# A change to a kernel

A Trainium2 kernel in raw Bass. Each change is traced through the code before it is run; then its result is given, and at the end why.

## The inputs

From the reference program:

~~~python
kernel_name = 'mk_adaln_d4_jaxref_r8_b0dc43'
~~~

The reference program's inputs, by name, type and shape:

~~~text
L0_attn_x: float32 [16, 256, 128]
L0_attn_w_qkv: float32 [128, 384]
L0_attn_w_out: float32 [128, 128]
L0_attn_bandha_gate: float32 [16, 8]
L0_ffn_gate_w: float32 [64, 128]
L0_ffn_gate_bias: float32 [64]
L0_ffn_w_gate: float32 [64, 128, 64]
L0_ffn_w_up: float32 [64, 128, 64]
L0_ffn_w_down: float32 [64, 64, 128]
L0_c: float32 [16, 128]
L0_wmod: float32 [128, 768]
L1_attn_Wq: float32 [128, 256]
L1_attn_Wk: float32 [128, 256]
L1_attn_Wv: float32 [128, 256]
L1_attn_Wo: float32 [256, 128]
L1_attn_lambda_q1: float32 [16, 8]
L1_attn_lambda_k1: float32 [16, 8]
L1_attn_lambda_q2: float32 [16, 8]
L1_attn_lambda_k2: float32 [16, 8]
L1_attn_rms_scale: float32 [16]
L1_ffn_Wfc_s: float32 [128, 512]
L1_ffn_bfc_s: float32 [512]
L1_ffn_Wproj_s: float32 [512, 128]
L1_ffn_bproj_s: float32 [128]
L1_ffn_Wr: float32 [128, 8]
L1_ffn_Wfc: float32 [8, 128, 512]
L1_ffn_bfc: float32 [8, 512]
L1_ffn_Wproj: float32 [8, 512, 128]
L1_ffn_bproj: float32 [8, 128]
L1_c: float32 [16, 128]
L1_wmod: float32 [128, 768]
L2_attn_Wq: float32 [128, 128]
L2_attn_bq: float32 [128]
L2_attn_Wk: float32 [8, 128]
L2_attn_Wv: float32 [8, 128]
L2_attn_bv: float32 [8]
L2_attn_Wo: float32 [128, 128]
L2_attn_bo: float32 [128]
L2_ffn_g1: float32 [128]
L2_ffn_g2: float32 [128]
L2_ffn_wq: float32 [128, 128]
L2_ffn_wk: float32 [128, 32]
L2_ffn_wv: float32 [128, 32]
L2_ffn_wo: float32 [128, 128]
L2_ffn_gate: float32 [128, 4]
L2_ffn_w1: float32 [4, 128, 384]
L2_ffn_w2: float32 [4, 384, 128]
L2_ffn_w3: float32 [4, 128, 384]
L2_c: float32 [16, 128]
L2_wmod: float32 [128, 768]
L3_attn_ln1_w: float32 [128]
L3_attn_ln1_b: float32 [128]
L3_attn_wq: float32 [128, 128]
L3_attn_bq: float32 [128]
L3_attn_wk: float32 [128, 128]
L3_attn_bk: float32 [128]
L3_attn_wv: float32 [128, 128]
L3_attn_bv: float32 [128]
L3_attn_wo: float32 [128, 128]
L3_attn_bo: float32 [128]
L3_attn_ln2_w: float32 [128]
L3_attn_ln2_b: float32 [128]
L3_attn_fc_w: float32 [128, 512]
L3_attn_fc_b: float32 [512]
L3_attn_proj_w: float32 [512, 128]
L3_attn_proj_b: float32 [128]
L3_ffn_w_router: float32 [8, 128]
L3_ffn_w1: float32 [8, 128, 176]
L3_ffn_w2: float32 [8, 176, 128]
L3_ffn_w3: float32 [8, 128, 176]
L3_c: float32 [16, 128]
L3_wmod: float32 [128, 768]
~~~

## The kernel

This version passes the check below. Parts that the changes do not touch are left out, as marked.

~~~python
from contextlib import ExitStack
import numpy as np
import concourse.bass as bass
from concourse import mybir
P = 128
F32 = mybir.dt.float32
BF16 = mybir.dt.bfloat16
ALU = mybir.AluOpType
ACT = mybir.ActivationFunctionType
AX = mybir.AxisListType.X
NB, T, D = 16, 256, 128
NTOK = NB * T
# ... lines 13 to 62 left out
        self.MOD = self.sb("MOD", [P, 4, 6, NB])
        self.HALF = self.sb("HALF", [P, 64])
        self.ONES = self.sb("ONES", [P, P])
        self.counts = {k: 0 for k in ("in", "act", "step", "run", "pos", "val", "t", "hi", "res", "mid", "lo", "z", "tm")}
        self.bank = [ctx.enter_context(nc.psum_tensor(f"bank{i}", [P, 512], F32)) for i in range(8)]
        self.ID = self.CST[:, C_ID:C_ID + P]
        self.MEAN = self.CST[:, C_MEAN:C_MEAN + P]
    def sb(self, name, shape, dt=F32, ctx=None):
        return (ctx or self.ctx).enter_context(self.nc.sbuf_tensor(name, shape, dt))
    def sem(self, name):
        if name not in self.sems:
            self.sems[name] = self.ctx.enter_context(self.nc.semaphore(name))
        return self.sems[name]
# ... lines 76 to 78 left out
    NG = NTOK // (G * P)
# ... lines 80 to 90 left out
        xv = x_in.rearrange("b (g p) d -> p (b g) d", p=P)
# ... lines 92 to 147 left out
    NG = NTOK // (G * P)
# ... lines 149 to 175 left out
        self.sem, self.base, self.per = sem, 0, 1
    def value(self, b, k=None):
        return b * self.per + (self.base + (self.per if k is None else k))
def after(eng, signal, b, k=None):
    value = signal.value(b, k)
    if not isinstance(value, int) or value > 0:
        eng.wait_ge(signal.sem, value)
def signals(c, **per):
    found = []
    for name, n in per.items():
        s = c.free.pop() if c.free else Signal(c.sem(name))
        s.per = n
        found.append(s)
    return found
def close(c, found, n=NB):
    for s in found:
        s.base += n * s.per
    c.free.extend(reversed(found))
def attention_phase(c, cfg):
    nc, bank = c.nc, c.bank
    NH, HK, HV, VW = cfg["NH"], cfg["HK"], cfg["HV"], cfg["VW"]
    causal, rope, diff = cfg["causal"], cfg.get("rope"), cfg.get("diff")
    centered, eps = cfg["centered"], cfg["eps"]
# ... lines 199 to 219 left out
    SRC, DST = cfg["src"], cfg["dst"]
    LEAD = cfg["lead"]
    with ExitStack() as ctx:
        sb = lambda name, shape, dt=F32: c.sb(cfg["name"] + name, shape, dt, ctx)
# ... lines 224 to 227 left out
        XC, SQ, XN = (sb(n, [P, T]) for n in ("XC", "SQ", "XN"))
        H = sb("H", [P, LEAD, T])
        VE, RS, DG = sb("VE", [P, 2]), sb("RS", [P, 2]), sb("DG", [P, 2, P])
# ... lines 231 to 248 left out
        COL = sb("COL", [P, 4])
# ... lines 250 to 259 left out
        w_in, zeroed, vx_ones, sg_ready, sgm_ready, gate_mm, gate_ready, ls_ready, le_ready, lam_ready = (
            c.sem(cfg["name"][0:2] + n) if n in ("w_in", "zeroed", "vx_ones") else c.sem(n)
            for n in ("w_in", "zeroed", "vx_ones", "sg_ready", "sgm_ready", "gate_mm", "gate_ready",
                      "ls_ready", "le_ready", "lam_ready"))
        rows_in, rows_ready = c.sem(cfg["name"][0:2] + "rows_in"), c.sem(cfg["name"][0:2] + "rows_ready")
        S = signals(c, mean_ready=int(centered), xc_ready=int(centered), sq_ready=1, var_ready=1, ve_ready=1, rs_ready=1, dg_ready=1, bc_ready=1,
                    xn_ready=1, h_ready=1, qk_ready=QK, qk_copied=QK, half_ready=int(bool(rope)), rope_ready=int(bool(rope)),
                    hi_ready=R, res_ready=R, mid_ready=R, lo_ready=R, high_sent=32, mid_sent=32, parts_sent=16 * 10, high_sent_1=32 * (R - 1), mid_sent_1=32 * (R - 1), parts_sent_1=16 * 8 * (R - 1),
                    v_ready=1, v_copied=1, s_ready=NH, s_used=NH, nmq_ready=4 * int(causal), mt_ready=2, mhi_ready=2, mlo_ready=2, go=2,
                    st_ready=NH, p_ready=NH, pv_done=NU, ct_ready=NS, t_ready=NS, rc_ready=NS, cx_ready=NS,
                    dif_ready=2 * NS * DF, csq_ready=DF, cm_ready=2 * DF, cr_ready=DF, cxn_ready=DF,
# ... lines 271 to 279 left out
        loads = [(WQ[:, :], cfg["wq"]), (WK[:, :], cfg["wk"]), (WV[:, :], cfg["wv"]),
                 (WO[:, :, :].rearrange("p r d -> p (r d)"), cfg["wo"])]
# ... lines 282 to 296 left out
        has = lambda stage, t: not isinstance(t, int) or 0 <= t + stage < NB
        tok = lambda b: slice(b * T, (b + 1) * T) if isinstance(b, int) else bass.ds(b * T, T)
        one = lambda b: slice(b, b + 1) if isinstance(b, int) else bass.ds(b, 1)
        LOOPED = (NB - 1 - LEAD) // LEAD * LEAD
        def steps(eng, step):
            for t in range(-LEAD, 1):
                step(t, t % LEAD)
            with eng.Fori(0, LOOPED // LEAD) as i:
                for k in range(1, LEAD + 1):
                    step(i * LEAD + k, k % LEAD)
            for t in range(LOOPED + 1, NB + 1):
                step(t, t % LEAD)
# ... lines 309 to 357 left out
            def step(t, m):
                if isinstance(t, int) and t <= 0 and has(LEAD - 1, t):
                    sp.wait_ge(zeroed, 2)
                    sp.wait_ge(rows_ready, 4 * (t + LEAD - 1) + 2)
                if has(LEAD - 1, t):
                    b, j = t + LEAD - 1, (m + LEAD - 1) % LEAD
                    for r in range(R):
                        after(sp, st_ready, b - LEAD)
                        heads = slice(16 * r, 16 * r + 16)
                        kheads = slice(16 * r, 16 * r + min(HK, 16))
                        group = lambda n: slice(HD * n, HD * n + HD)
                        first_q, first_k = (0, 2, 4), (0, 1, 3)
                        for a, ready, sent in ((0, hi_ready, high_sent[r]), (1, mid_ready, mid_sent[r]), (2, lo_ready, parts_sent[r])):
                            after(sp, ready, b, r + 1)
                            if r == a == 0:
                                for z in range(2):
                                    sp.dma_start(QH[MAX0 + z:MAX0 + z + 1, j, :, :], ZR[:, :]).then_inc(parts_sent[0].sem, 16)
                            sp.dma_start(QH[group(first_q[a]), j, heads, :], SPL[:, r, a, 0, :]).then_inc(sent.sem, 16)
                            sp.dma_start(KH[group(first_k[a]), j, kheads, :], SPL[0:KR, r, a, 1, :]).then_inc(sent.sem, 16)
                        for a, sent in ((0, high_sent[r]), (1, mid_sent[r])):
                            after(sp, sent, b)
                            for n, pair in enumerate(PAIRS):
                                if pair[0] == a and n != first_q[a]:
                                    sp.dma_start(QH[group(n), j, heads, :], QH[group(first_q[a]), j, heads, :]).then_inc(parts_sent[r].sem, 16)
                                if pair[1] == a and n != first_k[a]:
                                    sp.dma_start(KH[group(n), j, kheads, :], KH[group(first_k[a]), j, kheads, :]).then_inc(parts_sent[r].sem, 16)
# ... lines 384 to 644 left out
        def _(v):
            def fill(j, parts):
                if j == 0:
                    v.wait_ge(rows_in, 32)
                for part in parts:
                    rows = (slice(32, 64), slice(64, KROWS))[part // 2]
# ... lines 651 to 668 left out
            def turned(b, j, s):
# ... lines 670 to 676 left out
                scale = RC[:, :, :].unsqueeze(3).to_broadcast([P, 2, 4 * PK, VW])
# ... lines 678 to 696 left out
            def step(t, m):
                for h in range(NH):
# ... lines 699 to 759 left out
                    if has(-1, t):
# ... lines 761 to 772 left out
                        if h == L_TMP:
# ... lines 774 to 781 left out
                            v.tensor_tensor(DST[:, tok(b)], DST[:, tok(b)], TMP[:, :], ALU.add).then_inc(x_updated.sem, 1)
                    for g, a in ahead(h, L_HALF):
                        if has(a, t):
                            after(v, mhi_ready, t + a, g + 1)
                            v.tensor_tensor(M2[:, g, 1, :], bank[7][0:HG, 0:T], M2[:, g, 0, :], ALU.subtract).then_inc(mlo_ready.sem, 1)
# ... lines 787 to 793 left out
    close(c, S)
    for s in c.maxima_sent:
        s.base += NB * s.per
def tok(b, n=T):
    return slice(b * n, (b + 1) * n) if isinstance(b, int) else bass.ds(b * n, n)
def one(b):
    return slice(b, b + 1) if isinstance(b, int) else bass.ds(b, 1)
# ... lines 801 to 827 stand in the diff
            for dst, src in loads:
                sp.dma_start(dst, c.ins[src]).then_inc(w_in, 16)
            for dst, src, sem in prefetch:
# ... lines 831 to 938 stand in the diff
    N = NT_TILES
    G = 8
    with ExitStack() as ctx:
        sb = lambda nm, shape, dt=F32: c.sb(name + "c" + nm, shape, dt, ctx)
        PB, W = sb("PB", [P, N, E]), sb("W", [P, N, E])
        R1, R2, R3, R4 = (sb(f"R{k}", [P, N]) for k in range(4))
        GG = G if E == 64 else E
        KEY = sb("KEY", [P, N, GG])
        RK, SELG, CMP = sb("RK", [P, N, GG]), sb("SELG", [P, N, GG]), sb("CMP", [P, N, GG, GG])
# ... lines 948 to 962 left out
        loads = [(BIAS[:, :], "rbias")] if E == 64 else []
# ... lines 964 to 971 left out
        def _(act):
            if E == 64:
                nc.scalar.activation(PB[:, :, :], LG[:, :, :], ACT.Sigmoid).then_inc(r_act, 1)
# ... lines 975 to 977 left out
            for k in range(NK + 1):
                if k < NK:
# ... lines 980 to 986 left out
                    nc.scalar.copy(CB3[0:EP, pl, t], o).then_inc(r_hi, 1)
# ... lines 988 to 1106 left out
def experts_phase(c, cfg, NT, W1, W3, W2, CB3, CBF, w_in, nw):
    nc, bank, name = c.nc, c.bank, cfg["name"]
    NCH, sel, glu, fn = cfg["NCH"], cfg["sel"], cfg["glu"], cfg["fn"]
    F = 512
    NI = NTOK // F
    new = [s is not None and (m == 0 or sel[m - 1] != s) for m, s in enumerate(sel)]
    NBC = sum(new)
    kth = [sum(new[:m + 1]) - 1 for m in range(NCH)]
    gated = [s is not None for s in sel]
    NGT = sum(gated)
# ... lines 1117 to 1120 left out
    with ExitStack() as ctx:
        sb = lambda nm, shape, dt=F32: c.sb(name + "e" + nm, shape, dt, ctx)
        SG, HS, T1 = sb("SG", [P, 2, F]), sb("HS", [P, 4, F]), sb("T1", [P, F])
        SELB = sb("SELB", [P, max(NBC, 1), P], BF16)
        COL, FB, BPJ, TMP = sb("COL", [P, 1]), sb("FB", [P, NCH]), sb("BPJ", [8, P]), sb("TMP", [P, T])
# ... lines 1126 to 1131 left out
        S = signals(c, e_g=NCH, e_u=NCH * int(glu), e_act=NCH, e_bc=NBC, e_t1=NCH * int(glu), e_hs=NGT, e_dn=NCH,
                    e_y=int(CBF is not None), e_tmp=2 * int(bool(cfg.get("ybias") or cfg.get("plus"))), e_used=2)
# ... lines 1134 to 1139 left out
        def steps(eng, step):
            for i in range(2):
                step(i, i)
            with eng.Fori(0, (NI - 2) // 2) as k:
                for j in range(2):
                    step(k * 2 + (2 + j), j)
# ... lines 1146 to 1195 left out
            def step(i, j):
                for m in range(NCH):
                    up(i, j, m)
                    if m >= 2:
                        down(i, j, m - 2)
                    elif not isinstance(i, int) or i > 0:
                        down(i - 1, 1 - j, NCH - 2 + m)
# ... lines 1203 to 1208 left out
            def step(i, j):
                for m in range(NCH):
                    q = (j * NCH + m) % 2
                    after(act, g_ready, i, m + 1)
                    if glu:
                        after(act, t1_ready, i, m - 1)
                    elif gated[m]:
                        after(act, hs_ready, i - 1 if m == 0 else i, gi[(m - 1) % NCH])
                    if not gated[m]:
                        slot_used(act, i, m)
                    dst = HS[:, m % 4, :] if not gated[m] else SG[:, q, :]
                    nc.scalar.activation(dst, bank[q][:, :], fn, bias=FB[:, m:m + 1] if cfg.get("hbias") else 0.0)\
                        .then_inc(act_done.sem, 1)
# ... lines 1222 to 1240 left out
            def step(i, j):
                for m in range(NCH):
                    q = (j * NCH + m) % 2
                    if m == 2 and (not isinstance(i, int) or i > 0):
                        finish(i - 1, 1 - j)
                    if not gated[m]:
                        continue
                    after(v, act_done, i, m + 1)
                    a = SG[:, q, :]
                    if glu:
                        after(v, u_ready, i, m + 1)
                        after(v, hs_ready, i, gi[m])
                        v.tensor_tensor(T1[:, :], a, bank[2 + q][:, :], ALU.mult).then_inc(t1_ready.sem, 1)
                        after(v, t1_ready, i, m + 1)
                        a = T1[:, :]
                    after(v, bc_ready, i, kth[m] + 1)
                    slot_used(v, i, m)
                    v.tensor_tensor(HS[:, m % 4, :], a, bank[4 + (j * NBC + kth[m]) % 2][:, :], ALU.mult).then_inc(hs_ready.sem, 1)
# ... lines 1259 to 1262 left out
    nc, bank = c.nc, c.bank
    N = NT_TILES
    with ExitStack() as ctx:
        sb = lambda nm, shape, dt=F32: c.sb("l" + nm, shape, dt, ctx)
# ... lines 1267 to 1271 left out
        w_in = c.sem("l_w_in")
        S = signals(c, l_x=1, l_p=1, l_v=1, l_rl=1, l_ex=1, l_f=1, l_m1=1, l_kv=1, l_ks=1, l_m2=1, l_num=1,
                    l_dq=1, l_dn=2, l_rd=1, l_at=1, l_t=1, l_att=1, l_o=1, l_y=1)
        xr, pr, vr, rl, ex, fr, m1, kv, ks, m2, num, dq, dn, rd, at, tr, att, orr, yr = S
        has = lambda stage, t: not isinstance(t, int) or 0 <= t + stage < N
        def steps(eng, step):
            for t in range(-2, 2):
                step(t, t % 2)
            with eng.Fori(0, (N - 4) // 2) as i:
                for k in range(2, 4):
                    step(i * 2 + k, k % 2)
            for t in range(N - 2, N + 1):
                step(t, t % 2)
        loads = [(WQKV[:, :], "wqkv3"), (BIAS[:, :], "bqkv3"), (WO[:, :], "wo3"), (BO[:, :], "bo3")]
# ... lines 1286 to 1292 left out
            def step(t, p):
                if has(1, t):
                    after(act, pr, t + 1)
                    after(act, fr, t)
                    qk = bank[1 - p][:, 0:256]
                    nc.scalar.activation(EX[:, :], qk, ACT.Exp).then_inc(ex.sem, 1)
                    nc.scalar.activation(RL[:, :], qk, ACT.Relu).then_inc(rl.sem, 1)
                    after(act, m1, t - 1)
                    nc.scalar.copy(V[:, 1 - p, :], bank[1 - p][:, 256:384]).then_inc(vr.sem, 1)
                if has(-1, t):
                    after(act, tr, t - 1)
                    after(act, orr, t - 2)
                    nc.scalar.copy(ATT[:, :], bank[2][:, 0:P]).then_inc(att.sem, 1)
                if has(2, t):
                    b, j = t + 2, p
                    after(act, pr, b - 2)
                    nc.scalar.copy(X[:, j, :], NT[:, tok(b, P)]).then_inc(xr.sem, 1)
# ... lines 1310 to 1313 left out
            def step(t, p):
                if has(-1, t):
                    b, j = t - 1, 1 - p
                    after(pe, at, b)
                    after(pe, att, b - 1)
                    pe.transpose(bank[2][:, 0:P], AT[:, j, :], c.ID).then_inc(tr.sem, 1)
                    after(pe, att, b)
                    after(pe, yr, b - 1)
                    pe.matmul(bank[3][:, 0:P], WO[:, :], ATT[:, :], start=True, stop=True).then_inc(orr.sem, 1)
                if has(2, t):
                    b, j = t + 2, p
                    after(pe, xr, b)
                    after(pe, vr, b - 2)
                    pe.matmul(bank[j][:, 0:384], c.ONES[0:1, :], BIAS[:, :], start=True, stop=False)
                    pe.matmul(bank[j][:, 0:384], X[:, j, :], WQKV[:, :], start=False, stop=True).then_inc(pr.sem, 1)
# ... lines 1329 to 1331 left out
            def step(t, p):
                if has(1, t):
                    b, j = t + 1, 1 - p
                    fk = FQK[:, j, P:2 * P].rearrange("p (h d) -> p d h", d=8).unsqueeze(2).to_broadcast([P, 8, 8, 16])
                    vv = V[:, j, :].rearrange("p (h e) -> p e h", e=8).unsqueeze(1).to_broadcast([P, 8, 8, 16])
                    after(pool, vr, b)
                    after(pool, fr, b)
                    after(pool, kv, b - 2)
                    nc.gpsimd.tensor_tensor(M1[:, j, :, :, :], fk, vv, ALU.mult).then_inc(m1.sem, 1)
# ... lines 1341 to 1389 left out
        sb = lambda nm, shape, dt=F32: c.sb(cfg["name"] + nm, shape, dt, ctx)
        NCH, E = cfg["NCH"], cfg.get("E")
        NT = sb("NT", [P, NTOK])
        W1, W2 = sb("W1", [P, NCH * P]), sb("W2", [P, NCH, P])
        W3 = sb("W3", [P, NCH * P]) if cfg["glu"] else None
        w_in = c.sem(cfg["name"] + "w_in")
        loads = [(W1[:, :], cfg["w1"], w_in), (W2[:, :, :].rearrange("p m d -> p (m d)"), cfg["w2"], w_in)]
# ... lines 1397 to 1406 left out
def sparse_ffn(c, cfg):
    nc, bank = c.nc, c.bank
    E, N, CAP = 64, NT_TILES, cfg["CAP"]
    G, NQ, AHEAD = 8, 16, 8
    ROW, DUMMY = D + E, P
    NC4 = N // 4
    with ExitStack() as outer:
        ob = lambda nm, shape, dt=F32: c.sb("s" + nm, shape, dt, outer)
        W13, W2 = ob("W13", [P, E, P]), ob("W2", [P, E // 2, P])
        IDX = ob("IDX", [P, E], mybir.dt.int32)
        w_in = c.sem("s_w_in")
        XW = nc.dram_tensor("rows_and_weights", (DUMMY + NTOK, ROW), F32, kind="Internal").ap()
        ACC = [nc.dram_tensor(f"sums{a}", (DUMMY + NTOK, D), F32, kind="Internal").ap() for a in range(2)]
        token_rows = lambda a: a[DUMMY:DUMMY + NTOK, :].rearrange("(p n) d -> p n d", p=P)
        NT = c.HT
        with ExitStack() as ctx:
            sb = lambda nm, shape, dt=F32: c.sb("r" + nm, shape, dt, ctx)
            LG = sb("LG", [P, N, E])
            norm_phase(c, cfg, NT, LG, [(W13[:, :, :].rearrange("p e x -> p (e x)"), "w13_0", w_in),
                                        (W2[:, :, :].rearrange("p e x -> p (e x)"), cfg["w2"], w_in)])
            XTM, ZT = sb("XTM", [P, N, ROW]), sb("ZT", [P, D])
# ... lines 1428 to 1432 left out
            SEL, RUN = sb("SEL", [P, N, E], BF16), sb("RUN", [P, N, E], BF16)
            LOW, ONE = sb("LOW", [P, P], BF16), sb("ONE", [P, P], BF16)
            DG = sb("DG", [P, N, E], BF16)
            DA, DB = (LG[:, :, :].rearrange("p n e -> p (n e)").bitcast(BF16)[:, h * N * E:(h + 1) * N * E].rearrange("p (n e) -> p n e", e=E)
                      for h in range(2))
            OHA, OHB = sb("OHA", [P, N // 4 * G, 16, 8], BF16), sb("OHB", [P, 16, N // 4, E], BF16)
            TAB = sb("TAB", [P, 28])
# ... lines 1440 to 1599 left out
        with ExitStack() as ctx:
            sb = lambda nm, shape, dt=F32: c.sb("x" + nm, shape, dt, ctx)
            XG, XT4, SG, HM = sb("XG", [P, AHEAD, 4, ROW]), sb("XGT", [P, 2, 4, P]), sb("SG", [P, 2, 4, 64]), sb("HM", [P, 2, 4, 64])
            HTR, Y, LD = sb("HTR", [P, 2, 2, P]), sb("Y", [P, 4, 4, D]), sb("LD", [P, 2, N, D])
            LS = sb("LS", [P, 2, 4, D])
# ... lines 1605 to 1607 left out
            rows_in, added, sums_in = [c.sem(f"s_rows{k}") for k in range(AHEAD)], [c.sem(f"s_added{a}") for a in range(2)], S2[0:8]
# ... lines 1609 to 1611 left out
            def _(pool):
                def gather(e):
                    q = e // 4
                    nc.gpsimd.indirect_dma_start(XG[:, q % AHEAD, e % 4, :], None, XW[:, :], bass.IndirectOffsetOnAxis(IDX[:, e:e + 1], 0),
                                                 bounds_check=DUMMY + NTOK - 1, oob_is_err=True).then_inc(rows_in[q % AHEAD], 16)
                def scatter(e):
                    if e >= 2:
                        pool.wait_ge(added[e % 2], 16 * (e // 2))
                    nc.gpsimd.indirect_dma_start(ACC[e % 2][:, :], bass.IndirectOffsetOnAxis(IDX[:, e:e + 1], 0), Y[:, e // 4 % 4, e % 4, :], None,
                                                 bounds_check=DUMMY + NTOK - 1, oob_is_err=True, compute_op=ALU.add).then_inc(added[e % 2], 16)
# ... lines 1622 to 1690 left out
            def _(v):
                for t in range(NQ + 2):
                    q = t
                    if q < NQ:
# ... lines 1695 to 1698 left out
                        for k in range(4):
                            made = v.scalar_tensor_tensor(HM[:, q % 2, k, :], SG[:, q % 2, k, :], XG[:, q % AHEAD, k, D + 4 * q + k:D + 4 * q + k + 1],
                                                          bank[2 + q % 2][:, k * P + 64:(k + 1) * P], ALU.mult, ALU.mult)
                        made.then_inc(h_done.sem, 1)
# ... lines 1703 to 1709 left out
                    if 0 <= q < NQ:
                        after(v, down_done, 0, q + 1)
                        if q >= 4:
                            for a in range(2):
                                v.wait_ge(added[a], 16 * 2 * (q - 3))
                        for h in range(2):
                            made = v.tensor_copy(Y[:, q % 4, h:4:2, :], bank[4 + 2 * (q % 2) + h][:, 0:2 * P].rearrange("p (k d) -> p k d", k=2))
                        made.then_inc(y_copied.sem, 1)
# ... lines 1718 to 1724 left out
                for g in range(8):
# ... lines 1726 to 1728 left out
                    v.tensor_tensor(LS[:, g % 2, :, :], LD[:, 0, 4 * g:4 * g + 4, :], LD[:, 1, 4 * g:4 * g + 4, :], ALU.add).then_inc(summed.sem, 1)
# ... lines 1730 to 1733 left out
            def _(sp):
                for a in range(2):
                    sp.wait_ge(added[a], 16 * E // 2)
                for g in range(8):
                    for a in range(2):
                        sp.dma_start(LD[:, a, 4 * g:4 * g + 4, :], token_rows(ACC[a])[:, 4 * g:4 * g + 4, :]).then_inc(sums_in[g].sem, 16)
    close(c, S, 1)
    close(c, S2, 1)
def routed_ffn(c, cfg):
# ... lines 1743 to 1749 stand in the diff
    I32 = mybir.dt.int32
# ... lines 1751 to 1766 stand in the diff
            RK, SELG, CMP = sb("RK", [P, N, E]), sb("SELG", [P, N, E]), sb("CMP", [P, N, E, E])
            SEL, LOW, ONE = sb("SEL", [P, N, E], BF16), sb("LOW", [P, P], BF16), sb("ONE", [P, P], BF16)
            SUM = sb("SUM", [P, 2, N, E])
            CUM = sb("CUM", [P, 2, E])
            NI, NS, NF, BASE = sb("NI", [P, E], I32), sb("NS", [P, E], I32), sb("NF", [P, E]), sb("BASE", [P, E])
# ... lines 1772 to 1775 left out
            S = signals(c, g_tab=16, g_zeroed=3, g_zero_out=16 * 5, g_shifted=1, g_exp=1, g_turned=8, g_copied=8, g_sel=1, g_pos=1, g_w=1,
# ... lines 1777 to 1783 left out
            @block.sync
            def _(sp):
                sp.dma_start(TAB[:, :], c.ins["tiles8"]).then_inc(tab_in.sem, 16)
# ... lines 1787 to 1797 stand in the diff
                nc.gpsimd.memset(ZB[:, :], 0.0).then_inc(zeroed.sem, 1)
                nc.gpsimd.memset(ONE[:, :], 1.0).then_inc(zeroed.sem, 1)
                nc.gpsimd.tensor_copy(LOW[:, :], c.CST[:, C_TRI:C_TRI + P]).then_inc(zeroed.sem, 1)
            @block.scalar
            def _(act):
                after(act, shifted, 0, 1)
                nc.scalar.activation(PB[:, :, :], PB[:, :, :], ACT.Exp).then_inc(exp_done.sem, 1)
                for g in range(8):
                    after(act, x_turned, 0, g + 1)
                    rows = bank[g % 2][:, :].rearrange("p (n d) -> p n d", n=4)
                    nc.scalar.copy(XTM[:, 0, 4 * g:4 * g + 4, 0:D], rows)
                    nc.scalar.copy(XTM[:, 1, 4 * g:4 * g + 4, 0:D], rows).then_inc(x_copied.sem, 1)
                for g in range(8):
                    after(act, w_turned, 0, g + 1)
                    nc.scalar.copy(CBF[0:E, tok(g, 512)], bank[2 + g % 2][0:E, :]).then_inc(w_copied.sem, 1)
# ... lines 1813 to 1833 left out
            def _(v):
# ... lines 1835 to 1840 left out
                v.tensor_tensor(PB[:, :, :], LG[:, :, :], bc3(R1[:, :]), ALU.subtract).then_inc(shifted.sem, 1)
# ... lines 1842 to 1845 left out
                for a in range(E):
                    if a:
                        v.tensor_tensor(CMP[:, :, a, 0:a], KEY[:, :, 0:a], KEY[:, :, a:a + 1].to_broadcast([P, N, a]), ALU.is_ge)
                    made = v.tensor_tensor(CMP[:, :, a, a:E], KEY[:, :, a:E], KEY[:, :, a:a + 1].to_broadcast([P, N, E - a]), ALU.is_gt)
# ... lines 1850 to 1856 left out
                made = v.tensor_tensor(W[:, :, :], PB[:, :, :], bc3(R2[:, :]), ALU.mult)
                made.then_inc(w_ready.sem, 1)
# ... lines 1859 to 1880 left out
                then(v.tensor_tensor(RP[:, 1, :], R1[:, :], RP[:, 0, :], ALU.subtract))
                then(v.tensor_scalar(SLOT[:, :, :], RP[:, :, :], -1.0, None, ALU.add))
                after(v, tab_in, 0, 16)
# ... lines 1884 to 1890 stand in the diff
                then(v.tensor_reduce(TF[:, :], TE[:, :, :], AX, ALU.add))
                then(v.tensor_scalar(EXPERT[:, :], TF[:, :], E - 1.0, None, ALU.min))
                after(v, w_copied, 0, 8)
                after(v, x_copied, 0, 8)
                step_done.per = count[0]
        close(c, S, 1)
        experts_phase(c, dict(cfg, name="f1", NCH=4, sel=[None] * 4, glu=False, hbias="hb1s", rows=(XTM, SLOT, XS, rows_out)),
                      NT, W1, None, W2[:, 32:36, :], None, CBF, w_in, 2)
        with ExitStack() as ctx:
            sb = lambda nm, shape, dt=F32: c.sb("y" + nm, shape, dt, ctx)
            XG, XT2, HS = sb("XG", [P, RING, 2, ROW]), sb("XT", [P, 2, TILE]), sb("HS", [P, 2, 4, TILE])
            Y, ID2, FB = sb("Y", [P, 4, 2, D]), sb("ID", [P, 4, 2], I32), sb("FB", [P, 32])
            WT = sb("WT", [P, 4, 4 * P])
            LD, LS = sb("LD", [P, 2, N, D]), sb("LS", [P, 2, 4, D])
            S2 = signals(c, **{f"s_sums{g}": 32 for g in range(8)}, **{f"y_rows{g}": 16 * TILES // RING for g in range(RING)},
                         **{f"y_weights{g}": 4 * TILES for g in range(4)}, y_b_in=16, y_turned=TILES, y_t_copied=TILES, y_up=2 * TILES,
# ... lines 1907 to 1913 stand in the diff
                sp.dma_start(FB[:, :], c.ins["hb1r"]).then_inc(b_in.sem, 16)
                for j in range(TILES):
                    expert = sp.value_load(EXPERT[0:1, j:j + 1], min_val=0, max_val=E - 1)
                    if j >= 4:
                        after(sp, up_done, 0, 2 * j - 6)
                    sp.dma_start(WT[:, j % 4, :], WALL[:, bass.ds(expert * 512, 512)]).then_inc(weights_in[j % 4].sem, 16)
                    if j >= RING:
# ... lines 1921 to 1941 stand in the diff
                    j = t - 1
                    if 0 <= j < TILES:
                        after(pe, weights_in[j % 4], 0, 16 * (j // 4 + 1))
# ... lines 1945 to 1980 left out
            def _(act):
                after(act, b_in, 0, 16)
                for j in range(TILES):
# ... lines 1984 to 1986 left out
                    for m in range(4):
                        if m % 2 == 0:
                            after(act, up_done, 0, 2 * j + 1 + m // 2)
                        made = nc.scalar.activation(HS[:, j % 2, m, :], bank[2 + j % 2 * 2 + m // 2][:, m % 2 * TILE:(m % 2 + 1) * TILE],
                                                    ACT.Gelu_apprx_tanh, bias=FB[:, bass.ds(expert * 4 + m, 1)])
                        if m % 2:
                            made.then_inc(h_done.sem, 1)
            @block.vector
            def _(v):
                for t in range(TILES + 2):
                    j = t
                    if j < TILES:
# ... lines 1999 to 2001 left out
                        v.tensor_copy(XT2[:, j % 2, :], bank[j % 2][:, 0:TILE]).then_inc(turned_copied.sem, 1)
                    j = t - 2
                    if 0 <= j:
# ... lines 2005 to 2013 stand in the diff
                        made.then_inc(y_copied.sem, 1)
                def update(g):
                    after(v, sum_turned, 0, g + 1)
                    for n in range(2):
                        b = 2 * g + n
                        v.scalar_tensor_tensor(c.XT[:, tok(b)], bank[g % 2][:, n * T:(n + 1) * T], c.MOD[:, l, cfg["gmod"], one(b)], c.XT[:, tok(b)],
                                               ALU.mult, ALU.add).then_inc(x_updated.sem, 1)
                for g in range(8):
# ... lines 2022 to 2024 left out
                    v.tensor_tensor(LS[:, g % 2, :, :], LD[:, 0, 4 * g:4 * g + 4, :], LD[:, 1, 4 * g:4 * g + 4, :], ALU.add).then_inc(summed.sem, 1)
# ... lines 2026 to 2030 left out
def build(nc, ins, out):
    with ExitStack() as ctx:
# ... lines 2033 to 2056 left out
        with ExitStack() as part:
            NT = c.sb("NT3", [P, NTOK], F32, part)
# ... lines 2059 to 2065 left out
def layout(x):
# ... lines 2067 to 2106 left out
    up = lambda w: f(w.transpose(1, 0, 2).reshape(D, -1))
    down = lambda w: f(w.reshape(-1, P, D).transpose(1, 0, 2).reshape(P, -1))
    chunks = lambda b: f(b.reshape(-1, P).T)
    i["w13_0"], i["w2_0"] = up(np.concatenate([x["L0_ffn_w_gate"], x["L0_ffn_w_up"]], 2)), down(x["L0_ffn_w_down"])
    i["slots"], i["tiles"] = slot_tables(), bits16(np.broadcast_to(np.repeat(np.arange(NT_TILES), 64), (P, NT_TILES * 64)))
    i["wr0"], i["rbias"] = f(x["L0_ffn_gate_w"].T), f(np.broadcast_to(x["L0_ffn_gate_bias"], (P, 64)))
    i["w1_1"], i["w1_1s"] = up(x["L1_ffn_Wfc"]), f(x["L1_ffn_Wfc_s"])
# ... lines 2114 to 2120 stand in the diff
    i["w1_4"], i["w2_4"] = f(x["L3_attn_fc_w"]), down(x["L3_attn_proj_w"])
    i["hb4"], i["yb4"] = chunks(x["L3_attn_fc_b"]), col(x["L3_attn_proj_b"])
    i["sel2"], i["sel3"] = selector(4, 128, 4), selector(8, 176, 11)
    return i
def slot_tables():
    s, r = np.zeros((P, 28), np.float32), np.arange(P)
# ... lines 2127 to 2148 left out
~~~

## The check

Each version is built for the chip and then run in the instruction-level simulator with its race detector on. The run must end, and the outputs must be finite and agree with the reference within bounds. A version can fail by a data race, a semaphore race, a deadlock, NaN or inf, wrong values, a read of memory that it has not written, or a refusal by the build. The simulator fills memory that was never written with NaN and refuses most reads of bytes that still belong to an earlier tile.

## Change 1, to the kernel above

~~~diff
--- before.py
+++ after.py
@@ -801,27 +801,25 @@
 def norm_phase(c, cfg, NT, LG=None, prefetch=()):
     nc, bank, SRC, centered = c.nc, c.bank, cfg["nsrc"], cfg["ncentered"]
     E = cfg.get("E", 0) if LG is not None else 0
+    F, NG = 2 * T, NB // 2
+    EVEN_BANK, ODD_BANK, OUT_BANK, LG_BANK = bank[0:3], bank[3:5], bank[5:7], bank[7]
+    place = lambda g, n: (EVEN_BANK[g % 3] if n < 2 else ODD_BANK[g % 2])[:, n % 2 * P:(n % 2 + 1) * P]
     with ExitStack() as ctx:
         sb = lambda name, shape, dt=F32: c.sb(cfg["name"] + "n" + name, shape, dt, ctx)
-        XC, SQ, XN = sb("XC", [P, 4, T]), sb("SQ", [P, 2, T]), sb("XN", [P, T])
-        H = sb("H", [P, 4, T])
-        VE, RS, DG = sb("VE", [P, 2, 2]), sb("RS", [P, 2, 2]), sb("DG", [P, 2, 2, P])
+        ST, MV = sb("ST", [P, 4, 6]), sb("MV", [P, 2, 4, 2])
+        MM, VE, RS, NR, XN = sb("MM", [P, 4]), sb("VE", [P, 2, 4]), sb("RS", [P, 2, 4]), sb("NR", [P, 2, 4]), sb("XN", [P, 2, 4, P])
         COL, WR = sb("COL", [P, 2]), sb("WR", [P, max(E, 1)])
-        S = signals(c, n_mean=int(centered), n_xc=int(centered), n_sq=1, n_var=1, n_ve=1, n_rs=1, n_dg=1, n_bc=1, n_xn=1,
-                    n_h=1, n_copied=1, n_logits=int(E > 0), n_lg=int(E > 0))
-        mean, xc, sq, var, ve, rs, dg, bc, xn, hr, copied, logits, lg = S
+        S = signals(c, n_in=2, n_st=4, n_mv=4, n_ve=1 if centered else 2, n_rs=1, n_nr=1, n_xv=1, n_xa=1, n_out=1, n_h=2,
+                    n_logits=int(E > 0), n_lg=int(E > 0))
+        turned_in, st, mv, ve, rs, nr, xv, xa, turned_out, hr, logits, lg = S
         w_in = c.sem(cfg["name"] + "n_w_in")
         loads = ([(COL[:, 0:1], cfg["ngain"])] if cfg.get("ngain") else []) \
             + ([(COL[:, 1:2], cfg["nshift"])] if cfg.get("nshift") else []) + ([(WR[:, :], cfg["wr"])] if E else [])
-        has = lambda stage, t: not isinstance(t, int) or 0 <= t + stage < NB
-        def steps(eng, step):
-            for t in range(8):
-                step(t, t % 4)
-            with eng.Fori(0, 2) as i:
-                for k in range(8, 12):
-                    step(i * 4 + k, k % 4)
-            for t in range(16, NB + 4):
-                step(t, t % 4)
+        def gains(b):
+            if cfg.get("ngain"):
+                return COL[:, 0:1], (COL[:, 1:2] if cfg.get("nshift") else 0.0)
+            l, k = cfg["layer"], cfg["nmod"]
+            return c.MOD[:, l, k + 1, one(b)], c.MOD[:, l, k, one(b)]
         block = ctx.enter_context(nc.Block())
         @block.sync
         def _(sp):
@@ -831,108 +829,101 @@
                 sp.dma_start(dst, c.ins[src]).then_inc(sem, 16)
         @block.tensor
         def _(pe):
-            if loads:
-                pe.wait_ge(w_in, 16 * len(loads))
-            spare = c.ONES[:, :].bitcast(BF16)
-            def busy(n):
-                for _ in range(n):
-                    pe.matmul(bank[7][:, 0:2 * P], spare[:, 0:P], spare[:, :], start=True, stop=True)
-            def step(t, m):
-                busy(2)
-                if has(0, t) and centered:
-                    after(pe, xc, t - 2)
-                    pe.matmul(bank[m % 2][:, 0:T], c.MEAN, SRC[:, tok(t)], start=True, stop=True).then_inc(mean.sem, 1)
-                if has(-3, t):
-                    b, d = t - 3, (m - 3) % 2
-                    after(pe, dg, b)
-                    after(pe, xn, b - 2)
-                    for n in range(2):
-                        mm = pe.matmul(bank[4 + d][:, n * P:(n + 1) * P], c.ONES[:, :], DG[:, d, n, :], start=True, stop=True)
-                    mm.then_inc(bc.sem, 1)
-                busy(2)
-                if has(-1, t):
-                    d = (m - 1) % 2
-                    after(pe, sq, t - 1)
-                    after(pe, ve, t - 3)
-                    for n in range(2):
-                        mm = pe.matmul(bank[2 + d][:, n:n + 1], SQ[:, d, n * P:(n + 1) * P], c.MEAN[:, 0:1], start=True, stop=True)
-                    mm.then_inc(var.sem, 1)
-                busy(2)
-                if E and has(-4, t):
-                    b = t - 4
-                    after(pe, hr, b)
-                    after(pe, lg, b - 1)
-                    for n in range(2):
-                        mm = pe.matmul(bank[6][:, n * E:(n + 1) * E], H[:, m % 4, n * P:(n + 1) * P], WR[:, :],
+            for t in range(NG + 4):
+                g = t
+                if g < NG:
+                    after(pe, xv, g - 3)
+                    for n in range(4):
+                        if n == 2:
+                            after(pe, xa, g - 2)
+                        mm = pe.transpose(place(g, n), SRC[:, g * F + n * P:g * F + (n + 1) * P], c.ID)
+                        if n % 2:
+                            mm.then_inc(turned_in.sem, 1)
+                g = t - 2
+                if 0 <= g < NG:
+                    after(pe, xv, g)
+                    after(pe, hr, g - 2)
+                    for n in range(4):
+                        if n == 2:
+                            after(pe, xa, g)
+                        mm = pe.transpose(OUT_BANK[g % 2][:, n * P:(n + 1) * P], XN[:, g % 2, n, :], c.ID)
+                    mm.then_inc(turned_out.sem, 1)
+                g = t - 4
+                if E and 0 <= g:
+                    if g == 0:
+                        pe.wait_ge(w_in, 16 * len(loads))
+                    after(pe, hr, g)
+                    after(pe, lg, g - 1)
+                    for n in range(4):
+                        mm = pe.matmul(LG_BANK[:, n * E:(n + 1) * E], NT[:, g * F + n * P:g * F + (n + 1) * P], WR[:, :],
                                        start=True, stop=True)
                     mm.then_inc(logits.sem, 1)
-            steps(pe, step)
         @block.gpsimd
         def _(pool):
-            def step(t, m):
-                if has(-1, t):
-                    d = (m - 1) % 2
-                    after(pool, ve, t - 1)
-                    after(pool, dg, t - 3)
-                    nc.gpsimd.tensor_tensor(RS[:, d, :], VE[:, d, :], c.HALF[:, 0:2], ALU.pow).then_inc(rs.sem, 1)
-            steps(pool, step)
+            for g in range(NG):
+                after(pool, ve, g)
+                after(pool, xv, g - 2)
+                after(pool, nr, g - 2)
+                nc.gpsimd.tensor_tensor(RS[:, g % 2, :], VE[:, g % 2, :], c.HALF[:, 0:4], ALU.pow).then_inc(rs.sem, 1)
         @block.scalar
         def _(act):
-            def step(t, m):
-                if has(0, t):
-                    if centered:
-                        after(act, xc, t)
-                    after(act, var, t - 2)
-                    nc.scalar.activation(SQ[:, m % 2, :], XC[:, m, :] if centered else SRC[:, tok(t)], ACT.Square).then_inc(sq.sem, 1)
-                if has(-4, t):
-                    after(act, hr, t - 4)
-                    nc.scalar.copy(NT[:, tok(t - 4)], H[:, m % 4, :]).then_inc(copied.sem, 1)
-            steps(act, step)
+            for t in range(1, NG + 3):
+                g = t - 1
+                if g < NG:
+                    after(act, nr, g)
+                    after(act, turned_out, g - 2)
+                    for n in (2, 3):
+                        made = nc.scalar.activation(XN[:, g % 2, n, :], place(g, n), ACT.Identity,
+                                                    bias=NR[:, g % 2, n:n + 1] if centered else 0.0, scale=RS[:, g % 2, n:n + 1])
+                    made.then_inc(xa.sem, 1)
+                g = t - 3
+                if 0 <= g:
+                    if g == 0 and loads:
+                        act.wait_ge(w_in, 16 * len(loads))
+                    after(act, turned_out, g)
+                    for n in range(2):
+                        scale, shift = gains(2 * g + n)
+                        nc.scalar.activation(NT[:, tok(2 * g + n)], OUT_BANK[g % 2][:, n * T:(n + 1) * T], ACT.Identity, bias=shift, scale=scale)\
+                            .then_inc(hr.sem, 1)
         @block.vector
         def _(v):
-            if loads:
-                v.wait_ge(w_in, 16 * len(loads))
-            def step(t, m):
-                if has(-2, t):
-                    b, d = t - 2, m % 2
-                    after(v, rs, b)
-                    after(v, bc, b - 2)
-                    v.tensor_scalar(DG[:, d, 0, :], c.ID, RS[:, d, 0:1], None, ALU.mult)
-                    v.tensor_scalar(DG[:, d, 1, :], c.ID, RS[:, d, 1:2], None, ALU.mult).then_inc(dg.sem, 1)
-                if has(0, t) and centered:
-                    after(v, mean, t)
-                    after(v, xn, t - 4)
-                    v.tensor_tensor(XC[:, m, :], SRC[:, tok(t)], bank[m % 2][:, 0:T], ALU.subtract).then_inc(xc.sem, 1)
-                if has(-1, t):
-                    b, d = t - 1, (m - 1) % 2
-                    after(v, var, b)
-                    after(v, rs, b - 2)
-                    v.tensor_scalar(VE[:, d, :], bank[2 + d][:, 0:2], cfg["neps"], None, ALU.add).then_inc(ve.sem, 1)
-                if has(-3, t):
-                    b, j, d = t - 3, (m - 3) % 4, (m - 3) % 2
-                    after(v, bc, b)
-                    after(v, hr, b - 1)
-                    v.tensor_tensor(XN[:, :], XC[:, j, :] if centered else SRC[:, tok(b)], bank[4 + d][:, 0:T],
-                                    ALU.mult).then_inc(xn.sem, 1)
-                if has(-3, t):
-                    b, j = t - 3, (m - 3) % 4
-                    after(v, xn, b)
-                    after(v, copied, b - 4)
-                    if E:
-                        after(v, logits, b - 4)
-                    if cfg.get("ngain"):
-                        scale, shift = COL[:, 0:1], (COL[:, 1:2] if cfg.get("nshift") else 0.0)
+            for t in range(NG + 4):
+                g = t
+                if g < NG:
+                    after(v, mv, g - 1)
+                    for n in range(4):
+                        if n % 2 == 0:
+                            after(v, turned_in, g, n // 2 + 1)
+                        v.bn_stats(ST[:, n, :], place(g, n)).then_inc(st.sem, 1)
+                    after(v, xv, g - 2)
+                    for n in range(4):
+                        after(v, st, g, n + 1)
+                        v.bn_aggr(MV[:, g % 2, n, :], ST[:, n, :]).then_inc(mv.sem, 1)
+                g = t - 1
+                if 0 <= g < NG:
+                    after(v, rs, g)
+                    after(v, xa, g - 2)
+                    v.scalar_tensor_tensor(NR[:, g % 2, :], MV[:, g % 2, :, 0], -1.0, RS[:, g % 2, :], ALU.mult, ALU.mult).then_inc(nr.sem, 1)
+                    after(v, turned_out, g - 2)
+                    for n in (0, 1):
+                        made = v.tensor_scalar(XN[:, g % 2, n, :], place(g, n),
+                                               MV[:, g % 2, n, 0:1] if centered else 0.0, RS[:, g % 2, n:n + 1], ALU.subtract, ALU.mult)
+                    made.then_inc(xv.sem, 1)
+                g = t
+                if g < NG:
+                    after(v, mv, g)
+                    after(v, rs, g - 2)
+                    if centered:
+                        v.tensor_scalar(VE[:, g % 2, :], MV[:, g % 2, :, 1], cfg["neps"], None, ALU.add).then_inc(ve.sem, 1)
                     else:
-                        l, k = cfg["layer"], cfg["nmod"]
-                        scale, shift = c.MOD[:, l, k + 1, one(b)], c.MOD[:, l, k, one(b)]
-                    v.tensor_scalar(H[:, j, :], XN[:, :], scale, shift, ALU.mult, ALU.add).then_inc(hr.sem, 1)
-                if E and has(-4, t):
-                    b = t - 4
-                    after(v, logits, b)
-                    v.tensor_copy(LG[:, bass.ds(b * 2, 2) if not isinstance(b, int) else slice(2 * b, 2 * b + 2), 0:E],
-                                  bank[6][:, 0:2 * E].rearrange("p (n e) -> p n e", n=2)).then_inc(lg.sem, 1)
-            steps(v, step)
-    close(c, S)
+                        v.tensor_tensor(MM[:, :], MV[:, g % 2, :, 0], MV[:, g % 2, :, 0], ALU.mult).then_inc(ve.sem, 1)
+                        after(v, ve, g, 1)
+                        v.scalar_tensor_tensor(VE[:, g % 2, :], MM[:, :], cfg["neps"], MV[:, g % 2, :, 1], ALU.add, ALU.add).then_inc(ve.sem, 1)
+                g = t - 4
+                if E and 0 <= g:
+                    after(v, logits, g)
+                    v.tensor_copy(LG[:, 4 * g:4 * g + 4, 0:E], LG_BANK[:, 0:4 * E].rearrange("p (n e) -> p n e", n=4)).then_inc(lg.sem, 1)
+    close(c, S, NG)
 NT_TILES = NTOK // P
 def combine_phase(c, cfg, LG, CB3, CBF):
     nc, bank, E, name = c.nc, c.bank, cfg["E"], cfg["name"]
@@ -1743,7 +1734,7 @@
     nc, bank = c.nc, c.bank
     E, N, G, TILE = 8, NT_TILES, 8, 2 * P
     TILES = 2 * NTOK // TILE + E
-    ROW, DUMMY, RING = D + 2, P, 8
+    ROW, DUMMY, RING = D + 2, 2 * TILES * P, 8
     NCH = 36
     l = cfg["layer"]
     NT = c.HT
@@ -1751,16 +1742,16 @@
     with ExitStack() as outer:
         ob = lambda nm, shape, dt=F32: c.sb("g" + nm, shape, dt, outer)
         W1, W2 = ob("W1", [P, 4 * P]), ob("W2", [P, NCH, P])
-        w_in, rows_out, sums_zero = c.sem("g_w_in"), c.sem("g_rows_out"), c.sem("g_sums_zero")
+        w_in, rows_out = c.sem("g_w_in"), c.sem("g_rows_out")
         CBF, XTM = ob("CBF", [8, NTOK]), ob("XTM", [P, 2, N, ROW])
-        SLOT, EXPERT, TAB = ob("SLOT", [P, 2, N], I32), ob("EXPERT", [P, TILES], I32), ob("TAB", [P, N + TILES + 1])
+        SLOT, EXPERT, TAB = ob("SLOT", [P, 2, N], I32), ob("EXPERT", [P, TILES], I32), ob("TAB", [P, N + 3 * TILES])
         WALL = c.ins[cfg["w1"]]
-        ZB = ob("ZB", [P, 2112])
         XS = nc.dram_tensor("rows_by_slot", (TILES * TILE, ROW), F32, kind="Internal").ap()
-        ACC = [nc.dram_tensor(f"routed{a}", (DUMMY + NTOK, D), F32, kind="Internal").ap() for a in range(2)]
-        token_rows = lambda a: a[DUMMY:DUMMY + NTOK, :].rearrange("(p n) d -> p n d", p=P)
+        OUT = nc.dram_tensor("routed", (DUMMY + 2 * NTOK, D), F32, kind="Internal").ap()
+        token_rows = lambda a: OUT[DUMMY + a * NTOK:DUMMY + (a + 1) * NTOK, :].rearrange("(p n) d -> p n d", p=P)
         with ExitStack() as ctx:
             sb = lambda nm, shape, dt=F32: c.sb("u" + nm, shape, dt, ctx)
+            ZB = sb("ZB", [P, 2080])
             LG = sb("LG", [P, N, E])
             norm_phase(c, cfg, NT, LG, [(W1[:, :], "w1_1s", w_in), (W2[:, :, :].rearrange("p m d -> p (m d)"), cfg["w2"], w_in)])
             PB, KEY, W = sb("PB", [P, N, E]), sb("KEY", [P, N, E]), sb("W", [P, N, E])
@@ -1787,11 +1778,7 @@
                 after(sp, zeroed, 0, 1)
                 rows = XS.rearrange("(p n) d -> p (n d)", p=P)
                 for k in range(5):
-                    sp.dma_start(rows[:, 2080 * k:2080 * k + 2080], ZB[:, 0:2080]).then_inc(zero_out.sem, 16)
-                for a in range(2):
-                    rows = ACC[a].rearrange("(p n) d -> p (n d)", p=P)
-                    for k in range(2):
-                        sp.dma_start(rows[:, 2112 * k:2112 * k + 2112], ZB[:, :]).then_inc(sums_zero, 16)
+                    sp.dma_start(rows[:, 2080 * k:2080 * k + 2080], ZB[:, :]).then_inc(zero_out.sem, 16)
                 after(sp, zero_out, 0, 16 * 5)
             @block.gpsimd
             def _(pool):
@@ -1884,7 +1871,7 @@
                 for k in range(2):
                     then(v.tensor_tensor(KEY[:, :, :], SUM[:, 0, :, :], bc3(RP[:, k, :]), ALU.is_equal))
                     then(v.tensor_tensor(KEY[:, :, :], KEY[:, :, :], W[:, :, :], ALU.mult))
-                    v.tensor_copy(XTM[:, k, :, D], TAB[:, 0:N])
+                    v.tensor_scalar(XTM[:, k, :, D], TAB[:, 0:N], float(k * NTOK), None, ALU.add)
                     then(v.tensor_reduce(XTM[:, k, :, D + 1], KEY[:, :, :], AX, ALU.add))
                 then(v.tensor_tensor(TE[:, :, :], TAB[:, N:N + TILES].unsqueeze(2).to_broadcast([P, TILES, E]),
                                      CUM[:, 1, :].unsqueeze(1).to_broadcast([P, TILES, E]), ALU.is_ge))
@@ -1907,7 +1894,7 @@
                          y_h=2 * TILES, y_down=TILES, y_y=TILES, s_summed=8, s_sum_turned=8, s_x=16)
             sums_in, rows_in, weights_in = S2[0:8], S2[8:8 + RING], S2[8 + RING:12 + RING]
             b_in, turned, turned_copied, up_done, h_done, down_done, y_copied, summed, sum_turned, x_updated = S2[12 + RING:]
-            added, ADDED0 = [c.sem(f"s_added{a}") for a in range(2)], 16 * 32
+            scattered = [c.sem(f"y_scattered{k}") for k in range(4)]
             block = ctx.enter_context(nc.Block())
             @block.sync
             def _(sp):
@@ -1921,21 +1908,18 @@
                         after(sp, y_copied, 0, j - RING + 1)
                     sp.dma_start(XG[:, j % RING, :, :], XS[j * TILE:(j + 1) * TILE, :].rearrange("(p s) d -> p s d", p=P))\
                         .then_inc(rows_in[j % RING].sem, 16)
-                for a in range(2):
-                    sp.wait_ge(added[a], ADDED0 + 16 * TILES)
+                for k in range(4):
+                    sp.wait_ge(scattered[k], 8 * TILES)
                 for g in range(8):
                     for a in range(2):
-                        sp.dma_start(LD[:, a, 4 * g:4 * g + 4, :], token_rows(ACC[a])[:, 4 * g:4 * g + 4, :]).then_inc(sums_in[g].sem, 16)
+                        sp.dma_start(LD[:, a, 4 * g:4 * g + 4, :], token_rows(a)[:, 4 * g:4 * g + 4, :]).then_inc(sums_in[g].sem, 16)
             @block.gpsimd
             def _(pool):
-                pool.wait_ge(sums_zero, 16 * 4)
                 for j in range(TILES):
                     after(pool, y_copied, 0, j + 1)
                     for a in range(2):
-                        if j:
-                            pool.wait_ge(added[a], ADDED0 + 16 * j)
-                        nc.gpsimd.indirect_dma_start(ACC[a][:, :], bass.IndirectOffsetOnAxis(ID2[:, j % 4, a:a + 1], 0), Y[:, j % 4, a, :], None,
-                                                     bounds_check=DUMMY + NTOK - 1, oob_is_err=True, compute_op=ALU.add).then_inc(added[a], 16)
+                        nc.gpsimd.indirect_dma_start(OUT[:, :], bass.IndirectOffsetOnAxis(ID2[:, j % 4, a:a + 1], 0), Y[:, j % 4, a, :], None,
+                                                     bounds_check=DUMMY + 2 * NTOK - 1, oob_is_err=True).then_inc(scattered[j % 4], 16)
             @block.tensor
             def _(pe):
                 for t in range(TILES + 2):
@@ -2005,9 +1989,8 @@
                         after(v, down_done, 0, j + 1)
                         after(v, rows_in[j % RING], 0, 16 * (j // RING + 1))
                         if j >= 4:
-                            for a in range(2):
-                                v.wait_ge(added[a], ADDED0 + 16 * (j - 3))
-                        v.tensor_scalar(ID2[:, j % 4, :], XG[:, j % RING, :, D], TAB[:, N + TILES:N + TILES + 1], None, ALU.max)
+                            v.wait_ge(scattered[j % 4], 32 * (j // 4))
+                        v.tensor_tensor(ID2[:, j % 4, :], XG[:, j % RING, :, D], TAB[:, N + TILES + 2 * j:N + TILES + 2 * j + 2], ALU.max)
                         for s in range(2):
                             made = v.tensor_scalar(Y[:, j % 4, s, :], bank[6 + j % 2][:, s * P:(s + 1) * P], XG[:, j % RING, s, D + 1:D + 2], None,
                                                    ALU.mult)
@@ -2114,7 +2097,8 @@
     i["w2_1"] = f(np.concatenate([down(x["L1_ffn_Wproj"]), down(x["L1_ffn_Wproj_s"])], 1))
     i["hb1r"], i["hb1s"] = chunks(x["L1_ffn_bfc"]), chunks(x["L1_ffn_bfc_s"])
     p = np.arange(P, dtype=np.float32)[:, None]
-    i["tiles8"] = f(np.concatenate([P + p * NT_TILES + np.arange(NT_TILES)[None, :], np.broadcast_to(np.arange(40)[None, :], (P, 40)), p], 1).astype(np.float32))
+    i["tiles8"] = f(np.concatenate([80 * P + p * NT_TILES + np.arange(NT_TILES)[None, :], np.broadcast_to(np.arange(40)[None, :], (P, 40)),
+                                    np.arange(80)[None, :] * P + p], 1).astype(np.float32))
     i["wr1"], i["yb1"], i["eb1"] = f(x["L1_ffn_Wr"]), col(x["L1_ffn_bproj_s"]), f(x["L1_ffn_bproj"])
     i["w1_2"], i["w3_2"], i["w2_2"], i["wr2"] = up(x["L2_ffn_w1"]), up(x["L2_ffn_w3"]), down(x["L2_ffn_w2"]), f(x["L2_ffn_gate"])
     i["w1_3"], i["w3_3"], i["w2_3"], i["wr3"] = up(x["L3_ffn_w1"]), up(x["L3_ffn_w3"]), down(x["L3_ffn_w2"]), f(x["L3_ffn_w_router"].T)
~~~

### Trace

1. Hunks in order.
- `norm_phase` setup: groups of `F = 512` columns, `NG = 8`. Banks become 0-2 (even halves), 3-4 (odd halves), 5-6 (turned back) and 7 (logits). New tiles are `ST, MV, MM, VE, RS, NR, XN`; new signals have `per` 2, 4, 4, 1 or 2, and so on.
- `norm_phase` engines: the tensor, gpsimd, scalar and vector streams are rewritten. PE transposes; Vector does statistics and half of `XN`; Scalar does the other half and `NT`. The close uses `NG`.
- `routed_ffn` head: `DUMMY = 2*TILES*P`, one DRAM tensor `OUT`, `TAB` of N+3*TILES columns, `ZB` moved inward, `sums_zero` dropped.
- Zeroing: only `XS` is zeroed.
- Token column: `k*NTOK` is added.
- Expert block: four `scattered` semaphores, plain scatters, and a per-tile dummy table for `ID2`.
- `layout`: new `tiles8`.

2. PSUM reuse on PE. `after(pe, xv, g - 3)` guards bank `g % 3`. At g=3, bank 0 is rewritten once xv reaches base+1, which is Vector's read of group 0. Group 0's `bn_stats` reads of that bank were already waited by Vector through `after(v, st, g, n + 1)`. The odd bank 3+g%2 was last read by Scalar for g-2, and `after(pe, xa, g - 2)` stands before n=2. Vector's statistics on that bank finish before nr(g-2), which xa(g-2) needs. No pair of engines meets in a bank: even banks are read by Vector alone, and odd banks by Vector and then Scalar after nr.

3. Banks 5-6: PE writes for g after `after(pe, hr, g - 2)`, hr with per 2, so both Scalar reads are done. `turned_out` is on the last transpose, and the Trainium skill's TensorE page says matmuls complete in program order. Bank 7: `after(pe, lg, g - 1)` precedes the write, and Vector reads after logits. Four E-wide outputs with `start=True` never accumulate, so clearing each other's bits is harmless. 4*64 = 256 columns fit.

4. Can Pool overwrite `RS[:, g % 2]` while Scalar still uses it as a scale for g-2? Pool waits ve(g), xv(g-2) and nr(g-2), none of which is xa(g-2). Vector's own xa wait in iteration t=g is only for g-3. But ve(g) follows `after(v, turned_in, g, 2)`, and that second transpose pair follows `after(pe, xa, g - 2)` on PE. For g=2, xa(0) precedes turned_in(2,2), then st, mv, ve, rs. The chain orders it.

5. Other slots. `NR` is rewritten after xa(g-2). `XN` halves 0,1 wait turned_out(g-2) on Vector, and halves 2,3 the same on Scalar. `MV[g%2]`: xv(g-2) is waited before `bn_aggr`, and its nr and ve readers for g-2 lie upstream of xa(g-2) and rs(g-2). `VE` waits rs(g-2). `ST` waits mv(g-1). `MM` at g follows rs(g-1), which needed ve(g-1) in full.

6. Same-engine reads. `bn_aggr` waits st, `VE` waits mv in full, `NR` waits rs, and `XN` reads MV (waited the iteration before) and RS. The uncentered STT waits `ve, g, 1`. These are real waits, as the skill's VectorE page demands for a read after a write.

7. Deadlock, first trips. PE t=0 and t=1 need nothing. Vector t=0 gives ve(0), Pool gives rs(0). Vector t=1 takes turned_in(1), then rs(0), then gives nr(0) and xv(0). PE t=2 needs xa(0), given by Scalar t=1, then xv(0), and issues turned_out(0). Middle, t=6: PE needs xv(3), xa(4), xv(4), hr(2) and lg(1). xa(4) needs nr(4) from Vector t=5, which needs turned_in(5) and turned_out(2) from PE t=4. hr(2) is Scalar t=5 behind xa(4), whose needs are met. lg(1) is Vector t=5, needing logits(1) from PE t=5. Last: PE t=11 does logits(7), Scalar t=10 gives hr(7), Vector t=11 copies. No cycle appears.

8. Counts against `close(c, S, NG)`: turned_in 2, st 4, mv 4, ve 1 or 2, hr 2, the others 1 per group, each over 8 groups. All match. Unused logits and lg have per 0.

9. Arithmetic. The transposed tile has tokens on partitions, so statistics over 128 columns are over D. Centered is (x-mean)*rs on Vector, and Identity(rs*x - mean*rs) on Scalar with `NR = (MV*-1)*RS`. Uncentered uses mean²+eps+var, the mean square. After turning back, gain and shift are per-partition pointers on Scalar, `MOD[k+1]` scale and `MOD[k]` shift as before. Batch index 2g+n matches `n * T` columns. Logit tile 4g+n matches the old 2b+n.

10. Operands. Vector reads PSUM fp32 with at most one PSUM tensor input; SBUF starts are at partition 0; Pool touches SBUF only. `HALF[:, 0:4]` is inside [P,64]; its fill is in left-out lines, not judged. The arguments of `bn_stats` and `bn_aggr` are six and two wide, a consistent shape. `COL` is now read only by Scalar, which waits w_in at g=0; PE waits before `WR`. Scalar's pointer bias and scale are legal by the ScalarE page. Norm tiles shrink from over 13 KiB to under 5 KiB.

11. Routed table. TILES = 8192/256+8 = 40; DUMMY = 10240 = 80*128. `tiles8` has 32+40+80 = 152 columns = N+3*TILES. At j=39 the slice is 150:152. Real indices start at 10240; dummy values end at 79*128+127 = 10239, so `max` keeps a real index and replaces an empty row's 0. The bound is 18431, and the highest index is 10240+4096+4095 = 18431.

12. Are rows of `OUT` read unwritten, now that nothing zeros it? Each token has one slot for k=0 and one for k=1, written to DUMMY+k*NTOK+token. `token_rows(a)` covers exactly these 8192 rows, each written once. Dummy rows are never read. The sum of the two halves replaces the accumulate.

13. Do unordered scatters conflict? Dropping `compute_op` removes the read-modify-write. Indices are distinct across all 80 scatters: dummies by (2j+s, p), real rows by (k, token). Actual bytes are disjoint. A detector that took the whole `OUT` view would object; nothing printed shows that. This stays a risk.

14. Scatter semaphores. Two DMAs give 32 per visit. Vector at j=4 waits 32 on semaphore 0, both scatters of j=0; the next increments there need y_copied(4), so a partial count cannot mix. The end value is 10*32 = 320 = `8 * TILES`. The names are fresh, so base 0 holds.

15. `ZB`: 10240*130/128 = 10400 = 5*2080. Sync waits `zero_out` for 80 before the block ends, so freeing it with `ctx` is safe. The wait on `sums_zero` goes with its producers. The outer area loses 8448 bytes and gains 316 in `TAB`. `XTM[..., D]` is written after the `tab_in` wait, in the old instruction's place.

16. Weighing. No fault is found. The riskiest access is Pool's write of `RS` against Scalar's read, closed by `after(pe, xa, g - 2)` ahead of the second turned_in. Residual doubt lies in the detector's view of the unordered scatters and builder checks on the statistics instructions. The forecast is a pass.

Verdict before the run: it passes the check (chance of passing: 82 in 100).

### Result

The version passed the check.

## Why change 1 passed

A near version failed with a data race:

~~~text
PsumBankConflict: PSUM bank conflict (core 0): Activation READ(bank5) and the earlier PE WRITE(bank5) both use PSUM bank 5, partitions 0-31, and nothing orders them: the earlier instruction is PE instruction #2501 and engine Activation is only synchronized with PE instructions through #2499.
Prior Instruction I-9663 :  PE Matmult out=[dt.float32@bank5_set+384:[[512, 128], [1, 128]]] in=[dt.float32@CST_set:[[896, 128], [1, 128]], dt.float32@f0nXN_set+384:[[1024, 128], [1, 128]]] start_tensor_calc=True stop_tensor_calc=True is_transpose=True tile_size=(128, 128) tile_position=(0, 0)  update:S[xn_ready]++1
[cut]
~~~

From that version to this one:

~~~diff
--- before.py
+++ after.py
@@ -810,5 +810,5 @@
         MM, VE, RS, NR, XN = sb("MM", [P, 4]), sb("VE", [P, 2, 4]), sb("RS", [P, 2, 4]), sb("NR", [P, 2, 4]), sb("XN", [P, 2, 4, P])
         COL, WR = sb("COL", [P, 2]), sb("WR", [P, max(E, 1)])
-        S = signals(c, n_in=2, n_st=4, n_mv=4, n_ve=1 if centered else 2, n_rs=1, n_nr=1, n_xv=1, n_xa=1, n_out=2, n_h=2,
+        S = signals(c, n_in=2, n_st=4, n_mv=4, n_ve=1 if centered else 2, n_rs=1, n_nr=1, n_xv=1, n_xa=1, n_out=1, n_h=2,
                     n_logits=int(E > 0), n_lg=int(E > 0))
         turned_in, st, mv, ve, rs, nr, xv, xa, turned_out, hr, logits, lg = S
@@ -848,6 +848,5 @@
                             after(pe, xa, g)
                         mm = pe.transpose(OUT_BANK[g % 2][:, n * P:(n + 1) * P], XN[:, g % 2, n, :], c.ID)
-                        if n % 2:
-                            mm.then_inc(turned_out.sem, 1)
+                    mm.then_inc(turned_out.sem, 1)
                 g = t - 4
                 if E and 0 <= g:
@@ -882,6 +881,6 @@
                     if g == 0 and loads:
                         act.wait_ge(w_in, 16 * len(loads))
+                    after(act, turned_out, g)
                     for n in range(2):
-                        after(act, turned_out, g, n + 1)
                         scale, shift = gains(2 * g + n)
                         nc.scalar.activation(NT[:, tok(2 * g + n)], OUT_BANK[g % 2][:, n * T:(n + 1) * T], ACT.Identity, bias=shift, scale=scale)\
~~~

The near version breaks on the return path through `OUT_BANK`. PE writes four 128-column transposes into one bank, filling its 512 fp32 columns, and Scalar reads the bank back in two 256-column halves. The near version signalled after each half (`if n % 2:`), and Scalar waited with `after(act, turned_out, g, n + 1)`. Scalar could therefore read columns 0 to 255 while PE still wrote 256 to 511.

The message shows this. The unordered PE write is #2501, at `bank5_set+384` from `f0nXN_set+384`, which is n=3. Activation was synchronized only through #2499, which is n=1. The columns differ, but the bank and partitions are the same.

This version increments once, after n=3, and waits `after(act, turned_out, g)` before either read. The count falls to `n_out=1`, so `close` stays right. In the other direction, `after(pe, hr, g - 2)` with `n_h=2` holds PE until both reads of the bank's earlier group are done.

The deciding rule is that two engines may not use one bank and 32-partition quadrant at once, whichever columns they touch. The message applies it, and the Trainium skill's page on PSUM states it as a measured hardware error. The near version on a chip: not run.

The trace in hindsight. The forecast was right. Step 3 decided it: it places `turned_out` on the last transpose and uses hr with per 2 for the reverse direction. It never asks whether Scalar could start on half a bank, and it does not quote `after(act, turned_out, g)`, so this closure is only partial. Step 16 ranked the `RS` slot as riskiest instead of this bank. The recounts hold: 152 table columns, highest index 18431, 320 per `scattered` semaphore. Step 12's claim that each real row is written once rests on left-out slot lines. The pass settles, for the checker, step 13's doubt about unordered scatters into `OUT` and step 16's doubt about the statistics instructions.

To carry over. When a change packs several matmul or transpose outputs into one PSUM bank, check that the reader on another engine waits for the last write to the whole bank, not only for the columns it reads.
